# Causal masking of the query-side score maxima moved from TensorE into VectorE's reduction

A Trainium2 kernel in raw Bass, reviewed for correctness before it was run.

## The reference

~~~python
import numpy as np
import jax
import jax.numpy as jnp
def _softmax(x, axis=-1):
    return jax.nn.softmax(x, axis=axis)
def _gelu(x):
    return jax.nn.gelu(x, approximate=True)
def _silu(x):
    return jax.nn.silu(x)
def _sigmoid(x):
    return jax.nn.sigmoid(x)
def _layernorm(x, axis=-1, eps=1e-05):
    m = jnp.mean(x, axis=axis, keepdims=True)
    v = jnp.var(x, axis=axis, keepdims=True)
    return (x - m) / jnp.sqrt(v + eps)
def _scatter_add(tgt, idx, src, axis=0):
    return tgt.at[idx].add(src)
def _segment_sum(src, seg, n):
    return jax.ops.segment_sum(src, seg, n)
kernel_name = 'mk_early_fusion_d1_tok_img768_r4_f15a4a'
def setup_inputs(seed: int=0):
    np.random.seed(seed)
    _w = jnp.asarray
    def _rec_inputs():
        import jax
        import jax.numpy as jnp
        _rk = jax.random.key(seed)
        x = -9.30917e-05 + 1.0002 * jax.random.normal(jax.random.fold_in(_rk, 1), (64, 3, 224, 224), jnp.float32)
        txt = -0.000192023 + 1.00029 * jax.random.normal(jax.random.fold_in(_rk, 2), (64, 128, 192), jnp.float32)
        return (x, txt)
    x, txt = _rec_inputs()
    def _L0_tok_setup():
        import jax, jax.numpy as jnp
        import numpy as np
        PATCH = 16
        EPS = 1e-05
        def _shift(x, pad_spec):
            l, r, t, b = pad_spec
            H, W = (x.shape[2], x.shape[3])
            xp = jnp.pad(x, ((0, 0), (0, 0), (max(t, 0), max(b, 0)), (max(l, 0), max(r, 0))))
            h0 = -t if t < 0 else 0
            w0 = -l if l < 0 else 0
            return xp[:, :, h0:h0 + H, w0:w0 + W]
        key = jax.random.key(seed)
        k1, k2 = jax.random.split(key)
        B, C, H, Wd = (32, 3, 224, 224)
        patch_dim = PATCH * PATCH * 5 * C
        dim = 192
        x = jax.random.normal(k1, (B, C, H, Wd), dtype=jnp.float32)
        ln_gamma = jnp.ones((patch_dim,), dtype=jnp.float32)
        ln_beta = jnp.zeros((patch_dim,), dtype=jnp.float32)
        W = jax.random.normal(k2, (patch_dim, dim), dtype=jnp.float32) * patch_dim ** (-0.5)
        b = jnp.zeros((dim,), dtype=jnp.float32)
        return {'x': x, 'ln_gamma': ln_gamma, 'ln_beta': ln_beta, 'W': W, 'b': b}
    _L0_tok_all = _L0_tok_setup()
    _L0_tok_in = {k: v for k, v in _L0_tok_all.items() if k in ('ln_gamma', 'ln_beta', 'W', 'b')}
    del _L0_tok_all
    def _L0_attn_setup():
        import jax, jax.numpy as jnp
        import numpy as np
        N_HEAD = 12
        N_EMBD = 192
        BLOCK = 512
        THETA = 10000.0
        def _rope_tables(head_dim, end, theta=THETA):
            half = head_dim // 2
            freqs = 1.0 / theta ** (jnp.arange(0, head_dim, 2, dtype=jnp.float32) / head_dim)
            t = jnp.arange(end, dtype=jnp.float32)
            ang = jnp.outer(t, freqs)
            return (jnp.cos(ang), jnp.sin(ang))
        def _apply_rope(x, cos, sin):
            B, H, T, hd = x.shape
            xr = x.reshape(B, H, T, hd // 2, 2)
            x0, x1 = (xr[..., 0], xr[..., 1])
            c = cos[None, None, :T, :]
            s = sin[None, None, :T, :]
            o0 = x0 * c - x1 * s
            o1 = x0 * s + x1 * c
            return jnp.stack([o0, o1], axis=-1).reshape(B, H, T, hd)
        key = jax.random.key(seed)
        ks = jax.random.split(key, 9)
        B, T, C = (2, 512, N_EMBD)
        std = 0.02
        return {'x': jax.random.normal(ks[0], (B, T, C), jnp.float32), 'norm_scale': jnp.ones((C,), jnp.float32), 'norm_bias': jnp.zeros((C,), jnp.float32), 'W_attn': jax.random.normal(ks[1], (C, 3 * C), jnp.float32) * std, 'b_attn': jax.random.normal(ks[2], (3 * C,), jnp.float32) * std, 'W_proj': jax.random.normal(ks[3], (C, C), jnp.float32) * std, 'b_proj': jax.random.normal(ks[4], (C,), jnp.float32) * std, 'sinks': jax.random.normal(ks[5], (N_HEAD,), jnp.float32) * 0.5, 'rezero': jax.random.normal(ks[6], (1,), jnp.float32) * 0.1}
    _L0_attn_all = _L0_attn_setup()
    _L0_attn_in = {k: v for k, v in _L0_attn_all.items() if k in ('norm_scale', 'norm_bias', 'W_attn', 'b_attn', 'W_proj', 'b_proj', 'sinks', 'rezero')}
    del _L0_attn_all
    def _L0_ffn_setup():
        import jax, jax.numpy as jnp
        import numpy as np
        EPS_NORM = 1e-05
        RMS_EPS = 1e-05
        def _l2_normalize(v):
            n = jnp.sqrt(jnp.sum(v * v, axis=-1, keepdims=True))
            return v / jnp.maximum(n, EPS_NORM)
        def _rms_norm(x, weight, eps):
            ms = jnp.mean(x * x, axis=-1, keepdims=True)
            return x * jax.lax.rsqrt(ms + eps) * weight
        key = jax.random.key(seed)
        ks = jax.random.split(key, 6)
        B, T, D = (8, 1024, 192)
        S, F = (64, 768)
        x = jax.random.normal(ks[0], (B, T, D), dtype=jnp.float32)
        slots = 0.02 * jax.random.normal(ks[1], (S, D), dtype=jnp.float32)
        scale = jnp.ones((S,), dtype=jnp.float32)
        fc1_weight = 0.02 * jax.random.normal(ks[2], (S, D, F), dtype=jnp.float32)
        fc1_bias = jnp.zeros((S, F), dtype=jnp.float32)
        fc2_weight = 0.02 * jax.random.normal(ks[3], (S, F, D), dtype=jnp.float32)
        fc2_bias = jnp.zeros((S, D), dtype=jnp.float32)
        norm_weight = jnp.ones((D,), dtype=jnp.float32)
        return {'x': x, 'slots': slots, 'scale': scale, 'fc1_weight': fc1_weight, 'fc1_bias': fc1_bias, 'fc2_weight': fc2_weight, 'fc2_bias': fc2_bias, 'norm_weight': norm_weight}
    _L0_ffn_all = _L0_ffn_setup()
    _L0_ffn_in = {k: v for k, v in _L0_ffn_all.items() if k in ('slots', 'scale', 'fc1_weight', 'fc1_bias', 'fc2_weight', 'fc2_bias', 'norm_weight')}
    del _L0_ffn_all
    return {'x': x, 'txt': txt, 'L0_tok_ln_gamma': _L0_tok_in['ln_gamma'], 'L0_tok_ln_beta': _L0_tok_in['ln_beta'], 'L0_tok_W': _L0_tok_in['W'], 'L0_tok_b': _L0_tok_in['b'], 'L0_attn_norm_scale': _L0_attn_in['norm_scale'], 'L0_attn_norm_bias': _L0_attn_in['norm_bias'], 'L0_attn_W_attn': _L0_attn_in['W_attn'], 'L0_attn_b_attn': _L0_attn_in['b_attn'], 'L0_attn_W_proj': _L0_attn_in['W_proj'], 'L0_attn_b_proj': _L0_attn_in['b_proj'], 'L0_attn_sinks': _L0_attn_in['sinks'], 'L0_attn_rezero': _L0_attn_in['rezero'], 'L0_ffn_slots': _L0_ffn_in['slots'], 'L0_ffn_scale': _L0_ffn_in['scale'], 'L0_ffn_fc1_weight': _L0_ffn_in['fc1_weight'], 'L0_ffn_fc1_bias': _L0_ffn_in['fc1_bias'], 'L0_ffn_fc2_weight': _L0_ffn_in['fc2_weight'], 'L0_ffn_fc2_bias': _L0_ffn_in['fc2_bias'], 'L0_ffn_norm_weight': _L0_ffn_in['norm_weight']}
def reference(x, txt, L0_tok_ln_gamma, L0_tok_ln_beta, L0_tok_W, L0_tok_b, L0_attn_norm_scale, L0_attn_norm_bias, L0_attn_W_attn, L0_attn_b_attn, L0_attn_W_proj, L0_attn_b_proj, L0_attn_sinks, L0_attn_rezero, L0_ffn_slots, L0_ffn_scale, L0_ffn_fc1_weight, L0_ffn_fc1_bias, L0_ffn_fc2_weight, L0_ffn_fc2_bias, L0_ffn_norm_weight):
    import jax
    import jax.numpy as jnp
    def _L0_tok_ref(x, ln_gamma, ln_beta, W, b):
        import jax, jax.numpy as jnp
        import numpy as np
        PATCH = 16
        EPS = 1e-05
        def _shift(x, pad_spec):
            l, r, t, b = pad_spec
            H, W = (x.shape[2], x.shape[3])
            xp = jnp.pad(x, ((0, 0), (0, 0), (max(t, 0), max(b, 0)), (max(l, 0), max(r, 0))))
            h0 = -t if t < 0 else 0
            w0 = -l if l < 0 else 0
            return xp[:, :, h0:h0 + H, w0:w0 + W]
        shifts = [(1, -1, 0, 0), (-1, 1, 0, 0), (0, 0, 1, -1), (0, 0, -1, 1)]
        xs = jnp.concatenate([x] + [_shift(x, s) for s in shifts], axis=1)
        B, C5, H, Wd = xs.shape
        h, w = (H // PATCH, Wd // PATCH)
        t = xs.reshape(B, C5, h, PATCH, w, PATCH)
        t = t.transpose(0, 2, 4, 3, 5, 1)
        t = t.reshape(B, h * w, PATCH * PATCH * C5)
        mu = jnp.mean(t, axis=-1, keepdims=True)
        var = jnp.var(t, axis=-1, keepdims=True)
        tn = (t - mu) * jax.lax.rsqrt(var + EPS) * ln_gamma + ln_beta
        return jnp.einsum('bnp,pd->bnd', tn, W) + b
    def _L0_attn_ref(x, norm_scale, norm_bias, W_attn, b_attn, W_proj, b_proj, sinks, rezero):
        import jax, jax.numpy as jnp
        import numpy as np
        N_HEAD = 12
        N_EMBD = 192
        BLOCK = 512
        THETA = 10000.0
        def _rope_tables(head_dim, end, theta=THETA):
            half = head_dim // 2
            freqs = 1.0 / theta ** (jnp.arange(0, head_dim, 2, dtype=jnp.float32) / head_dim)
            t = jnp.arange(end, dtype=jnp.float32)
            ang = jnp.outer(t, freqs)
            return (jnp.cos(ang), jnp.sin(ang))
        def _apply_rope(x, cos, sin):
            B, H, T, hd = x.shape
            xr = x.reshape(B, H, T, hd // 2, 2)
            x0, x1 = (xr[..., 0], xr[..., 1])
            c = cos[None, None, :T, :]
            s = sin[None, None, :T, :]
            o0 = x0 * c - x1 * s
            o1 = x0 * s + x1 * c
            return jnp.stack([o0, o1], axis=-1).reshape(B, H, T, hd)
        B, T, C = x.shape
        H = N_HEAD
        hd = C // H
        xn = norm_scale * x + norm_bias
        qkv = xn @ W_attn + b_attn
        q, k, v = jnp.split(qkv, 3, axis=-1)
        q = q.reshape(B, T, H, hd).transpose(0, 2, 1, 3)
        k = k.reshape(B, T, H, hd).transpose(0, 2, 1, 3)
        v = v.reshape(B, T, H, hd).transpose(0, 2, 1, 3)
        cos, sin = _rope_tables(hd, T)
        q = _apply_rope(q, cos, sin)
        k = _apply_rope(k, cos, sin)
        scale = 1.0 / jnp.sqrt(jnp.float32(hd))
        att = jnp.einsum('bhqd,bhkd->bhqk', q, k) * scale
        causal = jnp.tril(jnp.ones((T, T), dtype=bool))
        att = jnp.where(causal[None, None], att, -jnp.inf)
        sink_col = jnp.broadcast_to(sinks.reshape(1, H, 1, 1), (B, H, T, 1))
        att = jnp.concatenate([sink_col, att], axis=-1)
        att = jax.nn.softmax(att, axis=-1)[..., 1:]
        y = jnp.einsum('bhqk,bhkd->bhqd', att, v)
        y = y.transpose(0, 2, 1, 3).reshape(B, T, C)
        y = (y @ W_proj + b_proj) * rezero
        return y
    def _L0_ffn_ref(x, slots, scale, fc1_weight, fc1_bias, fc2_weight, fc2_bias, norm_weight):
        import jax, jax.numpy as jnp
        import numpy as np
        EPS_NORM = 1e-05
        RMS_EPS = 1e-05
        def _l2_normalize(v):
            n = jnp.sqrt(jnp.sum(v * v, axis=-1, keepdims=True))
            return v / jnp.maximum(n, EPS_NORM)
        def _rms_norm(x, weight, eps):
            ms = jnp.mean(x * x, axis=-1, keepdims=True)
            return x * jax.lax.rsqrt(ms + eps) * weight
        xn = _rms_norm(x, norm_weight, RMS_EPS)
        tok = _l2_normalize(xn)
        sl = _l2_normalize(slots) * scale[:, None]
        logits = jnp.einsum('sd,btd->bst', sl, tok)
        dispatch_w = jax.nn.softmax(logits, axis=-1)
        combine_w = jax.nn.softmax(logits, axis=-2)
        y = jnp.einsum('btd,bst->bsd', xn, dispatch_w)
        y = jnp.einsum('sio,bsi->bso', fc1_weight, y) + fc1_bias
        y = jax.nn.gelu(y, approximate=False)
        y = jnp.einsum('sio,bsi->bso', fc2_weight, y) + fc2_bias
        out = jnp.einsum('bsd,bst->btd', y, combine_w)
        return out
    h = _L0_tok_ref(x, L0_tok_ln_gamma, L0_tok_ln_beta, L0_tok_W, L0_tok_b)
    h = jnp.concatenate([h, txt], axis=1)
    h = h + _L0_attn_ref(_layernorm(h, axis=-1), L0_attn_norm_scale, L0_attn_norm_bias, L0_attn_W_attn, L0_attn_b_attn, L0_attn_W_proj, L0_attn_b_proj, L0_attn_sinks, L0_attn_rezero)
    h = h + _L0_ffn_ref(_layernorm(h, axis=-1), L0_ffn_slots, L0_ffn_scale, L0_ffn_fc1_weight, L0_ffn_fc1_bias, L0_ffn_fc2_weight, L0_ffn_fc2_bias, L0_ffn_norm_weight)
    return h
_drawn_inputs = setup_inputs
def setup_inputs(seed=0):
    import zlib
    import numpy as np
    out = dict(_drawn_inputs(seed))
    spreads = {'L0_tok_ln_gamma': (1.0, 0.2),
     'L0_tok_ln_beta': (0.0, 0.1),
     'L0_tok_b': (0.0, 0.1),
     'L0_attn_norm_scale': (1.0, 0.6),
     'L0_attn_norm_bias': (0.0, 0.8),
     'L0_ffn_scale': (1.0, 0.6),
     'L0_ffn_fc1_bias': (0.0, 0.8),
     'L0_ffn_fc2_bias': (0.0, 0.711),
     'L0_ffn_norm_weight': (1.0, 0.6)}
    factors = {'L0_attn_W_attn': 8.0,
     'L0_attn_b_attn': 8.0,
     'L0_attn_W_proj': 8.0,
     'L0_attn_b_proj': 26.287,
     'L0_attn_sinks': 40.705,
     'L0_ffn_slots': 8.0,
     'L0_ffn_fc1_weight': 8.0,
     'L0_ffn_fc2_weight': 8.0}
    for name, (base, spread) in spreads.items():
        noise = np.random.default_rng([zlib.crc32(name.encode()), seed]).standard_normal(out[name].shape)
        drawn = base * np.exp(spread * noise) if base else spread * noise
        out[name] = jnp.asarray(drawn.astype(out[name].dtype))
    for name, factor in factors.items():
        out[name] = (out[name] * factor).astype(out[name].dtype)
    return out
~~~

## The kernel before

This version passed the check below.

Parts that the change does not touch are left out, as marked.

~~~python
from contextlib import ExitStack
import concourse.bass as bass
from concourse import mybir
F32 = mybir.dt.float32
BF16 = mybir.dt.bfloat16
ACT = mybir.ActivationFunctionType
ALU = mybir.AluOpType
AX = mybir.AxisListType
B = 64
C = 3
IMG = 224
PATCH = 16
GRID = IMG // PATCH
D = 192
HALF = D // 2
TXT = 128
PATCHES = GRID * GRID
T = PATCHES + TXT
TILE = PATCHES // 2
KP = PATCH * PATCH * 5 * C
ROWS = C * (PATCH + 2)
WIN2 = 9
EPS = 1e-5
NH = 12
HD = D // NH
PAIR = HD // 2
PARTS = 3
K_PART = [0, 0, 0, 1, 1, 2]
Q_PART = [0, 1, 2, 0, 1, 0]
SLOTS = len(K_PART)
SINK_ROW = SLOTS * HD
MAX_ROW = SINK_ROW + PARTS
STACK = MAX_ROW + PARTS
KEYS = T + 1
KTILES = [(0, 128, 0), (128, 128, 127), (256, KEYS - 256, 255)]
QTILES = [(0, 68), (68, 128), (196, 128)]
TTILES = [(0, TILE), (TILE, TILE), (2 * TILE, TXT)]
GROUPS = [(TILE, 0, 2), (TXT, 2, 3)]
STRIP = 32
EMBED_AT = [0, 5, 1, 0, 2, 0, 0, 0, 1, 0, 0, 4,
            1, 1, 1, 1, 1, 0, 0, 0, 0, 0, 0, 0]
EXPC = 295
MASKED = -1e30
NS = 64
F = 768
FC = F // 128
SQ, SE = 2, 2
GROUP = 4
SC, BK4, BK5, BK6, BK7 = 0, 4, 5, 6, 7
def early_fusion_kernel(nc, x, txt, gamma, beta, W, bias, nscale, nbias, Wa, ba, Wproj, bp, sinks, rezero, slots, scale,
                        fc1, b1, fc2, b2, nw, ident_c, causal_c, cos_c, sin_c, mult_c, out):
    wscr = nc.dram_tensor("centred_weights", (KP, D), F32, kind="Internal").ap()
    himg = nc.dram_tensor("residual_image", (B // GROUP, TILE, GROUP, 2, D), F32, kind="Internal").ap()
    htxt = nc.dram_tensor("residual_text", (B // GROUP, TXT, GROUP, D), F32, kind="Internal").ap()
    cscr = nc.dram_tensor("combine_weights", (B // GROUP, 2, NS, GROUP // 2, T), F32, kind="Internal").ap()
    oscr = nc.dram_tensor("expert_outputs", (B, NS, D), F32, kind="Internal").ap()
    with ExitStack() as ctx:
        def sb(name, shape, dt=F32, c=ctx):
            return c.enter_context(nc.sbuf_tensor(name, shape, dt))
        ps = ctx.enter_context(nc.psum_tensor("ps", [128, 8, 512], F32))
        ident = sb("ident", [128, 128])
        y_all = sb("y_all", [HALF + 1, 2, NS, B])
        with ExitStack() as layers:
            window_w = sb("window_w", [2 * ROWS, WIN2, D + 1], F32, layers)
            hb = sb("hb", [128, D], F32, layers)
            wqk = sb("wqk", [HALF + 1, 2, SQ * SE, HALF], F32, layers)
            wv = sb("wv", [HALF + 1, 2, D], F32, layers)
            wp = sb("wp", [HALF + 1, 2, D], F32, layers)
            nwb = sb("nwb", [128, D], F32, layers)
            slots_t = sb("slots_t", [HALF, 2, NS], F32, layers)
            sink_p = sb("sink_p", [1, PARTS, NH], BF16, layers)
            ident_b = sb("ident_b", [128, 128], BF16, layers)
            causal = sb("causal", [128, 128], BF16, layers)
            cos_t = sb("cos_t", [HALF, T], F32, layers)
            sin_t = sb("sin_t", [HALF, T], F32, layers)
            KN = KP // 128
            LOADS = 27
            with ExitStack() as work:
                def tmp(name, shape, dt=F32):
                    return work.enter_context(nc.sbuf_tensor(name, shape, dt))
                def sem(name):
                    return work.enter_context(nc.semaphore(name))
                wn = tmp("wn", [128, KN, D])
                gm, bt = tmp("gm", [128, KN]), tmp("bt", [128, KN])
                wmean = tmp("wmean", [128, 128])
                biasb = tmp("biasb", [128, D])
                wa = tmp("wa", [HALF, 2, 3 * D])
                ns, nb = tmp("ns", [HALF, 2]), tmp("nb", [HALF, 2])
                bar = tmp("bar", [1, 3 * D])
                brow = tmp("brow", [1, SQ * SE, HALF])
                bvrow = tmp("bvrow", [1, D])
                rz = tmp("rz", [HALF + 1, 1])
                sl, slsq = tmp("sl", [NS, D]), tmp("slsq", [NS, D])
                scl, sn = tmp("scl", [NS, 1]), tmp("sn", [NS, 1])
                half_c = tmp("half_c", [NS, 1])
                sink_r = tmp("sink_r", [1, NH])
                sink_rest = tmp("sink_rest", [1, NH])
                causal_f = tmp("causal_f", [128, 128])
                shifted = [tmp(f"shifted{s}", [ROWS, PATCH, D]) for s in range(5)]
                acc = tmp("acc", [ROWS, PATCH + 2, D])
# ... lines 101 to 106 left out
                with nc.Block() as block:
                    @block.sync
                    def _(sp):
                        loads = [
# ... lines 111 to 120 left out
                            (sl[:], slots),
                            (scl[:], scale.rearrange("(s o) -> s o", o=1)),
                            (sink_r[:], row(sinks)),
                            (ident[:], ident_c), (causal_f[:], causal_c),
                            (cos_t[:], cos_c), (sin_t[:], sin_c),
                        ]
# ... lines 127 to 162 left out
                        sp.dma_start(wv[HALF:HALF + 1, 0], bvrow[:]).then_inc(placed, 16)
                        sp.wait_ge(placed, 64)
                    @block.gpsimd
                    def _(pool):
                        pool.memset(wmean[:], 1.0 / KP)
                        pool.memset(half_c[:], 0.5)
                        for s in range(5):
                            pool.memset(shifted[s][:], 0.0)
                        pool.memset(acc[:], 0.0).then_inc(zeroed, 1)
                        pool.drain().then_inc(zeroed, 1)
                        pool.wait_ge(slot_sq, 1)
                        pool.tensor_tensor(sn[:], sn[:], half_c[:], ALU.pow).then_inc(slot_norm, 1)
                    @block.vector
                    def _(dve):
                        dve.wait_ge(loaded, 16 * LOADS)
                        dve.tensor_tensor_reduce(out=slsq[:], in0=sl[:], in1=sl[:], scale=1.0, scalar=0.0, op0=ALU.mult,
                                                 op1=ALU.add, accum_out=sn[:]).then_inc(slot_sq, 1)
                        dve.tensor_scalar(wp[:, 0, :], wp[:, 0, :], rz[:, 0:1], None, ALU.mult)
                        dve.tensor_scalar(wp[0:HALF, 1, :], wp[0:HALF, 1, :], rz[0:HALF, 0:1], None, ALU.mult)
                        dve.tensor_copy(ident_b[:], ident[:])
                        dve.tensor_copy(causal[:], causal_f[:])
                        dve.wait_ge(sums, 1)
                        dve.tensor_tensor(hb[:], ps[:, 0, 0:D], biasb[:], ALU.add)
                        dve.tensor_tensor(wn[:], wn[:], gm[:].unsqueeze(2).broadcast_to((128, KN, D)), ALU.mult
                                          ).then_inc(scaled, 1)
                        dve.wait_ge(slot_norm, 1)
                        dve.tensor_scalar(sn[:], sn[:], 1e-5, None, ALU.max)
                        dve.drain()
                        dve.reciprocal(sn[:], sn[:])
                        dve.drain()
                        dve.tensor_scalar(sl[:], sl[:], sn[:, 0:1], scl[:, 0:1], ALU.mult, ALU.mult).then_inc(slot_ready, 1)
                        dve.wait_ge(bias_mm, 1)
                        dve.tensor_tensor(bar[:, 0:512], ps[0:1, 2, :], bar[:, 0:512], ALU.add)
                        dve.tensor_tensor(bar[:, 512:3 * D], ps[0:1, 3, 0:3 * D - 512], bar[:, 512:3 * D], ALU.add)
                        for c in range(2):
                            dve.tensor_scalar(wa[:, c, :], wa[:, c, :], ns[:, c:c + 1], None, ALU.mult)
                        dve.drain()
                        for side in range(2):
                            k = 0.25 if side == 0 else 1.0
                            for e in range(2):
                                for c in range(2):
                                    src = wa[:, c, D * side:D * side + D].rearrange("p (h i e) -> p i h e", h=NH, e=2)[:, :, :, e]
                                    dve.tensor_scalar(wqk[0:HALF, c, 2 * side + e, :].rearrange("p (i h) -> p i h", h=NH),
# ... lines 206 to 223 left out
                        dve.wait_ge(shifts_in, 16 * 17)
                        for s, col in ((0, 1), (1, 0), (2, 2), (3, 1), (4, 1)):
                            dve.drain()
                            last = dve.tensor_tensor(acc[:, col:col + PATCH], acc[:, col:col + PATCH], shifted[s][:], ALU.add)
                        last.then_inc(window_sum, 1)
                    @block.tensor
                    def _(pe):
# ... lines 231 to 250 left out
            with ExitStack() as work:
                def tmp(name, shape, dt=F32):
                    return work.enter_context(nc.sbuf_tensor(name, shape, dt))
                xw = tmp("xw", [2 * ROWS, GRID, IMG])
                xw_cols = xw[:].rearrange("p i (j w) -> p (i j) w", w=PATCH)[:, :, 0:WIN2]
                xp = tmp("xp", [2 * ROWS, WIN2, PATCHES])
                strips, per_strip = tmp("strips", [128, PATCHES]), tmp("per_strip", [128, 1])
                xsq = tmp("xsq", [2 * ROWS, WIN2, PATCHES])
                h_new = [tmp(f"h_new{i}", [128, 3, D]) for i in range(2)]
                h_held = tmp("h_held", [128, 3, D])
                h1 = tmp("h1", [128, 3, D])
                xhat = tmp("xhat", [128, 3, D])
                z = tmp("z", [128, 3, D])
                ynorm = xhat
                xt = tmp("xt", [HALF + 1, 2, KEYS])
                zt = tmp("zt", [HALF, 2, T])
                yt = tmp("yt", [HALF + 1, 2, T])
                by_cos, by_sin = tmp("by_cos", [HALF, SQ, SE, T]), tmp("by_sin", [HALF, SQ, SE, T])
                rot = tmp("rot", [HALF, SQ, SE, T])
                rest = by_cos
                part = [tmp(f"part{i}", [HALF, SQ, SE, T], BF16) for i in range(PARTS)]
                kst = [tmp(f"kst{i}", [128, NH, 3 * 128], BF16) for i in range(2)]
                qst = [tmp(f"qst{i}", [128, NH, T], BF16) for i in range(2)]
                vaug = [tmp(f"vaug{i}", [128, 3, NH, STRIP]) for i in range(2)]
                prob = tmp("prob", [128, 8, 2 * EXPC])
                yraw = tmp("yraw", [128, 3, T])
                negmax, mrest = tmp("negmax", [128, 3, NH]), tmp("mrest", [128, 3, NH // 2])
                mpart = [tmp(f"mpart{g}", [128, 3, PARTS, NH // 2], BF16) for g in range(2)]
                mt = [tmp(f"mt{g}", [PARTS * NH // 2, T], BF16) for g in range(2)]
                rden = tmp("rden", [128, 3, NH])
                stat1, rstd1 = tmp("stat1", [TILE, 4]), tmp("rstd1", [TILE, 2])
                bn, mv1, mv2 = tmp("bn", [128, 3, 6]), tmp("mv1", [128, 3, 2]), tmp("mv2", [128, 3, 2])
                bn2 = tmp("bn2", [128, 3, 6])
                rstd2 = tmp("rstd2", [128, 3])
                zss, alpha, beta_t = tmp("zss", [128, 3]), tmp("alpha", [128, 3]), tmp("beta_t", [128, 3])
                pw = tmp("pw", [128, 3])
                neg_half, pos_half, neg_one, eps = (tmp(n, [128, 3]) for n in ("neg_half", "pos_half", "neg_one", "eps"))
                zero = tmp("zero", [128, 3, NH // 2])
                logit, lexp = tmp("logit", [128, 3, NS]), tmp("lexp", [128, 3, NS])
                lmax, lsum, lrec = tmp("lmax", [128, 3]), tmp("lsum", [128, 3]), tmp("lrec", [128, 3])
                comb = tmp("comb", [NS, T])
                dexp, dmax, dsum, drec = tmp("dexp", [NS, T]), tmp("dmax", [NS, 1]), tmp("dsum", [NS, 1]), tmp("drec", [NS, 1])
                disp = tmp("disp", [128, 3, NS])
                class Signal:
                    def __init__(self, name, per):
                        self.sem, self.per = work.enter_context(nc.semaphore(name)), per
                    def wait(self, engine, batch, k=None, apart=False):
                        k = self.per if k is None else k
                        if isinstance(batch, int):
# ... lines 300 to 343 left out
                prepared, sinks_in = (work.enter_context(nc.semaphore(n)) for n in ("prepared", "sinks_in"))
                with nc.Block() as block:
                    @block.vector
                    def _(dve):
                        for i in range(2):
                            dve.memset(kst[i][SINK_ROW:128], 1.0)
                            dve.memset(kst[i][0:SINK_ROW, :, KEYS:3 * 128], 0.0)
                            dve.memset(kst[i][0:SINK_ROW, :, 0:1], 0.0)
                            dve.memset(vaug[i][:], 0.0)
                        for t in (xw, xt, *h_new, mv1, mv2, negmax, zss, stat1):
                            dve.memset(t[:], 0.0)
                        dve.memset(neg_half[:], -0.5)
# ... lines 356 to 363 left out
                        for i in range(2):
                            dve.memset(vaug[i][:, :, :, HD:HD + 1], 1.0)
                            dve.memset(kst[i][SINK_ROW:MAX_ROW], 0.0)
                        dve.memset(xt[HALF:HALF + 1, 0, 1:KEYS], 1.0)
                        dve.drain().then_inc(prepared, 1)
                    @block.gpsimd
                    def _(pool):
                        for i in range(2):
                            pool.drain()
                            pool.memset(qst[i][SINK_ROW:128], 1.0)
                        pool.drain()
                        pool.memset(yt[HALF:HALF + 1, 0], 1.0)
# ... lines 376 to 378 left out
                    def _(sp):
                        sp.wait_ge(prepared, 1)
                        for i in range(2):
                            sp.dma_start(kst[i][SINK_ROW:MAX_ROW, :, 0:1], sink_p[:],
                                         allow_slow_non_contiguous=True).then_inc(sinks_in, 16)
                        sp.wait_ge(sinks_in, 32)
# ... lines 385 to 391 left out
                def _(sp):
# ... lines 393 to 407 left out
                    def stack(b, i, p, side):
                        st, which = ((qst[i], Q_PART), (kst[i], K_PART))[side]
                        for slot in range(SLOTS):
                            if which[slot] == p:
                                for e in range(SE):
                                    rows = slice(SE * slot + e, SINK_ROW, SE * SLOTS)
                                    dst = st[rows] if side == 0 else st[rows, :, 1:KEYS]
                                    sp.dma_start(dst, part[p][:, side, e, :]).then_inc(stack_in.sem, 16)
                    def step(b, i):
# ... lines 417 to 457 left out
                def _(pe):
# ... lines 459 to 478 left out
                                           skip_group_check=True)
                        if q == WIN2 - 1:
                            mm.then_inc(strips_mm.sem, 1)
                    def square_sums(b):
                        strips_ready.wait(pe, b)
                        for half in range(2):
                            col = 2 * (D + 1) + half
                            mm = pe.matmul(ps[0:TILE, BK7, col:col + 1], strips[:, TILE * half:TILE * (half + 1)],
                                           per_strip[:], start=True, stop=True)
                        mm.then_inc(squares_mm.sem, 1)
                    def scores(b, i, h):
                        bank = SC + 2 * (h % 2)
                        if h == 0:
                            stack_in.wait(pe, b)
                        if h < 2:
                            rope_ready.wait(pe, b + 1, h + 1)
                        else:
                            max_ready.wait(pe, b, h - 1)
                        for q, bk, col in ((2, bank, 0), (0, bank + 1, 0), (1, bank + 1, QTILES[0][1] + 1)):
                            q0, nq = QTILES[q]
                            keys = q0 + nq + 1
                            pe.matmul(ps[0:nq, bk, col:col + keys], qst[i][0:MAX_ROW, h, q0:q0 + nq],
                                      kst[i][0:MAX_ROW, h, 0:keys], start=True, stop=False)
                            mm = pe.matmul(ps[0:nq, bk, col + q0 + 1:col + keys], ident_b[:, 0:nq], causal[:, 0:nq],
                                           start=False, stop=True)
                        mm.then_inc(s_mm.sem, 1)
                    def scores_t(b, i, h):
                        bank = SC + 2 * (h % 2)
                        if h in (0, NH // 2):
                            max_in[h // (NH // 2)].wait(pe, b)
                        if h < 2:
                            max_ready.wait(pe, b, NH - 1 + h)
                        else:
                            exp_ready.wait(pe, b, h - 1)
                        k0, k1, k2 = (kst[i][0:STACK, h, 128 * k:128 * (k + 1)] for k in range(3))
                        q = qst[i][0:STACK, h]
                        n0 = T - EXPC
                        c1, c2 = n0, n0 + T - KTILES[1][2]
                        pe.matmul(ps[:, bank, 0:EXPC], k0, q[:, 0:EXPC], start=True, stop=False)
                        pe.matmul(ps[:, bank, 0:127], causal[:], ident_b[:, 1:128], start=False, stop=True)
                        pe.matmul(ps[:, bank + 1, 0:n0], k0, q[:, EXPC:T], start=True, stop=True)
                        pe.matmul(ps[:, bank + 1, c1:c2], k1, q[:, KTILES[1][2]:T], start=True, stop=False)
                        pe.matmul(ps[:, bank + 1, c1:c1 + 128], causal[:], ident_b[:], start=False, stop=True)
                        pe.matmul(ps[:, bank + 1, c2:EXPC], k2, q[:, KTILES[2][2]:T], start=True, stop=False)
                        pe.matmul(ps[:, bank + 1, c2:EXPC], causal[:], ident_b[:, 0:EXPC - c2], start=False,
                                  stop=True).then_inc(st_mm.sem, 1)
                    def values(b, i, g, k):
                        if k == 0:
# ... lines 527 to 530 left out
                            else:
                                pv_ready.wait(pe, b, g)
                        _, nk, q0 = KTILES[k]
                        col = sum(T - KTILES[n][2] for n in range(k))
                        for s in range(4):
                            h = 4 * g + s
                            mm = pe.matmul(ps[STRIP * s:STRIP * (s + 1), BK6, q0:T], vaug[i][0:nk, k, h, :],
                                           prob[0:nk, h % 8, col:col + T - q0], start=(k == 0), stop=(k == 2),
                                           skip_group_check=True)
                        if k == 2:
# ... lines 541 to 556 left out
                    def maxima(b, g):
                        for q, (q0, nq) in enumerate(QTILES):
                            mm = pe.transpose(ps[0:PARTS * NH // 2, (BK6, BK5)[g], :].bitcast(BF16)[:, q0:q0 + nq],
                                              mpart[g][0:nq, q].rearrange("p a h -> p (a h)"), ident_b[0:nq, 0:nq])
                        mm.then_inc(mt_mm.sem, 1)
                    def step(b, i):
# ... lines 563 to 642 left out
                        def project(side, e):
# ... lines 644 to 647 left out
                            for c in range(2):
                                k = HALF + 1 - c
                                mm = pe.matmul(ps[0:HALF, SC + 2 * side + e, 0:T], wqk[0:k, c, 2 * side + e, :],
                                               xt[0:k, c, 1:KEYS], start=(c == 0), stop=(c == 1))
                            if e == 1:
                                mm.then_inc(qk_mm.sem, 1)
# ... lines 654 to 686 left out
                def _(act):
# ... lines 688 to 696 left out
                    def store_maxima(b, i, g):
                        mt_ready[g].wait(act, b)
                        st_mm.wait(act, b - 2)
                        act.dma_start(qst[i][MAX_ROW:STACK, NH // 2 * g:NH // 2 * (g + 1), :], mt[g][:]
                            ).then_inc(max_in[g].sem, 16)
                    def step(b, i):
# ... lines 703 to 712 left out
                        if moe:
# ... lines 714 to 716 left out
                            for t, (_, nt) in enumerate(TTILES):
                                if t > 0:
                                    act.drain()
                                last = fn(lexp[0:nt].rearrange("p t s -> p (t s)"), z[0:nt, t, :], ACT.Square,
                                          accum_out=zss[0:nt, t:t + 1])
                            last.then_inc(zs_ready.sem, 1)
                        if moe:
                            zt_mm.wait(act, b - 1)
# ... lines 725 to 732 left out
                        if moe:
                            l_mm.wait(act, b - 1)
                            beta_ready.wait(act, b - 1)
                            for t, (_, nt) in enumerate(TTILES):
                                last = fn(logit[0:nt, t, :], ps[0:nt, BK5, NS * t:NS * (t + 1)], ACT.Copy,
                                          scale=beta_t[0:nt, t:t + 1])
                            last.then_inc(l_scaled.sem, 1)
                        if att:
                            mt_mm.wait(act, b, 1)
# ... lines 742 to 745 left out
                        if moe:
                            lmax_ready.wait(act, b - 1)
                            for t, (_, nt) in enumerate(TTILES):
                                last = fn(lexp[0:nt, t, :], logit[0:nt, t, :], ACT.Exp, bias=lmax[0:nt, t:t + 1],
                                          accum_out=lsum[0:nt, t:t + 1])
                            last.then_inc(ce_ready.sem, 1)
                        if moe:
                            dmax_ready.wait(act, b - 1)
                            fn(dexp[:], ps[0:NS, BK6, 0:T], ACT.Exp, bias=dmax[:, 0:1],
                               accum_out=dsum[:, 0:1]).then_inc(de_ready.sem, 1)
                        for h in range(NH):
                            if att:
# ... lines 758 to 777 left out
                            if front and h == 11:
                                xt_mm.wait(act, b + 2)
                                v_mm.wait(act, b + 1)
                                fn(xt[0:HALF, 0, 1:KEYS], ps[0:HALF, BK4, 0:T], ACT.Copy)
                                fn(xt[0:HALF, 1, 1:KEYS], ps[0:HALF, BK7, 0:T], ACT.Copy).then_inc(xt_ready.sem, 1)
                        if att:
                            heads_out(b, 2)
# ... lines 785 to 800 left out
                        fn(yraw[:, g, :], ps[:, BK6, 0:T], ACT.Copy).then_inc(pv_ready.sem, 1)
                    run(step, act)
                @block.vector
                def _(dve):
                    def norm_stats(src, bnt, mv):
                        for t, (_, nt) in enumerate(TTILES):
                            dve.bn_stats(bnt[0:nt, t, :], src[0:nt, t, :])
                        dve.drain()
                        for t, (_, nt) in enumerate(TTILES):
                            last = dve.bn_aggr(mv[0:nt, t, :], bnt[0:nt, t, :])
                        return last
                    def step(b, i):
                        moe, att, front = has(b - 1), has(b), has(b + 2)
                        for h in range(NH):
                            if att:
                                bank = SC + 2 * (h % 2)
                                if h == 0:
                                    mpart_ready.wait(dve, b - 1)
                                s_mm.wait(dve, b, h + 1)
                                for q, bk, col in ((2, bank, 0), (0, bank + 1, 0), (1, bank + 1, QTILES[0][1] + 1)):
                                    q0, nq = QTILES[q]
                                    last = dve.tensor_reduce(negmax[0:nq, q, h:h + 1], ps[0:nq, bk, col:col + q0 + nq + 1],
                                                             AX.X, ALU.max, negate=True)
                                last.then_inc(max_ready.sem, 1)
                            if moe and h == 1:
                                ln2_ready.wait(dve, b - 1)
                                ym_mm.wait(dve, b - 2)
                                zs_ready.wait(dve, b - 2)
                                for t, (_, nt) in enumerate(TTILES):
                                    last = dve.scalar_tensor_tensor(out=z[0:nt, t], in0=h1[0:nt, t], scalar=mv2[0:nt, t, 0:1],
                                                                    in1=nwb[0:nt], op0=ALU.subtract, op1=ALU.mult)
                                last.then_inc(z_ready.sem, 1)
                            if moe and h == 9:
                                l_scaled.wait(dve, b - 1)
                                for n, t0, t1 in GROUPS:
                                    last = dve.tensor_reduce(lmax[0:n, t0:t1], logit[0:n, t0:t1], AX.X, ALU.max, negate=True)
                                last.then_inc(lmax_ready.sem, 1)
                        if moe:
                            lt_mm.wait(dve, b - 1)
                            dve.tensor_reduce(dmax[:], ps[0:NS, BK6, 0:T], AX.X, ALU.max, negate=True
                                ).then_inc(dmax_ready.sem, 1)
                        if att:
                            mt_mm.wait(dve, b, 2)
                            max_in[1].wait(dve, b - 1)
                            dve.tensor_copy(mt[1][:], ps[0:PARTS * NH // 2, BK5, :].bitcast(BF16)[:, 0:T]
                                ).then_inc(mt_ready[1].sem, 1)
                        if moe:
# ... lines 848 to 850 left out
                            for n, t0, t1 in GROUPS:
                                last = dve.tensor_tensor(lexp[0:n, t0:t1], lexp[0:n, t0:t1], lrec[0:n, t0:t1].unsqueeze(
                                    2).broadcast_to((n, t1 - t0, NS)), ALU.mult)
                            last.then_inc(c_ready.sem, 1)
                        if moe:
                            de_ready.wait(dve, b - 1)
# ... lines 857 to 867 left out
                        if front:
                            rstd1_ready.wait(dve, b + 2)
                            held.wait(dve, b)
                            for t in range(2):
                                dve.scalar_tensor_tensor(out=h_new[i][0:TILE, t], in0=ps[0:TILE, BK7, (D + 1) * t:(D + 1) * t + D],
                                                         scalar=rstd1[:, t:t + 1], in1=hb[0:TILE], op0=ALU.mult, op1=ALU.add)
                            dve.drain()
                            txt_in.wait(dve, b + 2)
                            rstd2_ready.wait(dve, b + 1)
                            norm_stats(h_new[i], bn, mv1).then_inc(ln1_ready.sem, 1)
                        if moe:
                            d_mm.wait(dve, b - 1)
                            for n, t0, t1 in GROUPS:
                                last = dve.tensor_tensor(disp[0:n, t0:t1], ps[0:n, BK4, NS * t0:NS * t1].rearrange(
                                    "p (t s) -> p t s", s=NS), alpha[0:n, t0:t1].unsqueeze(2).broadcast_to(
                                    (n, t1 - t0, NS)), ALU.mult)
                            last.then_inc(dp_ready.sem, 1)
                        if front:
                            rstd2_ready.wait(dve, b + 2)
                            xt_mm.wait(dve, b + 1)
                            for t, (_, nt) in enumerate(TTILES):
                                last = dve.tensor_scalar(xhat[0:nt, t], h_new[i][0:nt, t], mv1[0:nt, t, 0:1],
                                                         rstd2[0:nt, t:t + 1], ALU.subtract, ALU.mult)
                            last.then_inc(xhat_ready.sem, 1)
                        if att:
                            for t, (_, nt) in enumerate(TTILES):
# ... lines 894 to 900 left out
                        if front:
                            for side in range(2):
# ... lines 903 to 906 left out
                                for table, dst in ((cos_t, by_cos), (sin_t, by_sin)):
                                    last = dve.tensor_tensor(dst[:, side], ps[0:HALF, SC + 2 * side:SC + 2 * side + 2, 0:T],
                                                             table[:].unsqueeze(1).broadcast_to((HALF, SE, T)), ALU.mult)
                                last.then_inc(rope_ready.sem, 1)
                        if att:
                            proj_mm.wait(dve, b)
                            held.wait(dve, b)
                            h_out.wait(dve, b - 1)
                            dve.tensor_tensor(h1[0:TILE, 0:2], ps[0:TILE, BK5, 0:2 * D].rearrange("p (t d) -> p t d", t=2),
                                              h_held[0:TILE, 0:2], ALU.add)
                            dve.tensor_tensor(h1[:, 2], ps[:, BK7, 0:D], h_held[:, 2], ALU.add).then_inc(h1_ready.sem, 1)
                            beta_ready.wait(dve, b - 1, apart=True)
                            dve.drain()
# ... lines 920 to 922 left out
                def _(pool):
# ... lines 924 to 926 left out
                    def maxima_parts(b, g):
                        six = negmax[:, :, NH // 2 * g:NH // 2 * (g + 1)]
                        max_ready.wait(pool, b, NH // 2 * (g + 1))
                        mt_mm.wait(pool, b - 1, g + 1)
                        pool.tensor_tensor(mpart[g][:, :, 0], six, zero[:], ALU.add)
                        pool.drain()
                        pool.tensor_tensor(mrest[:], six, mpart[g][:, :, 0], ALU.subtract)
# ... lines 934 to 939 left out
                    def step(b, i):
# ... lines 941 to 946 left out
                        if moe:
                            ln2_ready.wait(pool, b - 1)
                            dp_ready.wait(pool, b - 2)
                            var = mv2[:, :, 1]
                            pool.tensor_tensor(alpha[:], var, eps[:], ALU.add)
                            power(alpha[:], alpha[:], neg_half[:])
                            pool.drain()
# ... lines 954 to 956 left out
                            pool.drain()
                            pool.tensor_scalar(pw[:], pw[:], EPS, 1.0, ALU.add, ALU.mult)
                            power(pw[:], pw[:], neg_half[:])
                            pool.drain()
# ... lines 961 to 965 left out
                            pool.drain()
                            pool.tensor_scalar(pw[:], pw[:], 1e-5, 0.0, ALU.max, ALU.add)
                            power(pw[:], pw[:], neg_one[:])
                            pool.drain()
# ... lines 970 to 980 left out
                        if front:
# ... lines 982 to 985 left out
                            pool.drain()
                            pool.tensor_scalar(rstd1[:], rstd1[:], 0.0, EPS, ALU.max, ALU.add)
                            power(rstd1[:], rstd1[:], neg_half[0:TILE, 0:2]).then_inc(rstd1_ready.sem, 1)
                            ln1_ready.wait(pool, b + 2)
                            pool.tensor_tensor(rstd2[:], mv1[:, :, 1], eps[:], ALU.add)
                            power(rstd2[:], rstd2[:], neg_half[:]).then_inc(rstd2_ready.sem, 1)
                            for side in range(2):
                                rope_ready.wait(pool, b + 2, side + 1)
                                pool.tensor_tensor(rot[:, side, 0], by_cos[:, side, 0], by_sin[:, side, 1], ALU.subtract)
                                pool.tensor_tensor(rot[:, side, 1], by_sin[:, side, 0], by_cos[:, side, 1], ALU.add
                                                   ).then_inc(rot_ready.sem, 1)
                    run(step, pool)
        with ExitStack() as work:
            def tiles(name, shape, n):
                return [work.enter_context(nc.sbuf_tensor(f"{name}{i}", shape, F32)) for i in range(n)]
            def sems(name, n):
                return [work.enter_context(nc.semaphore(f"{name}{i}")) for i in range(n)]
            PAIRS, NPAIR, FH = 4, NS // 2, F // 2
# ... lines 1004 to 1008 left out
            b2_in, up_mm, gelu_ready, turn_mm, turned, down_mm, pair_ready = (work.enter_context(nc.semaphore(n)) for n in (
                "b2_in", "up_mm", "gelu_ready", "turn_mm", "turned", "down_mm", "pair_ready"))
            BUFS, NGROUP = 4, B // GROUP
            DUO = GROUP // 2
# ... lines 1013 to 1015 left out
            zeroed, mix_mm, summed = (work.enter_context(nc.semaphore(n)) for n in ("ow_zeroed", "mix_mm", "summed"))
# ... lines 1017 to 1152 left out
            def _(dve):
# ... lines 1154 to 1169 left out
                for g in range(NGROUP):
                    k = g % BUFS
                    dve.wait_ge(in_sem[k], 96 * (g // BUFS + 1))
                    for q in range(DUO):
# ... lines 1174 to 1179 left out
                        held_t = h_t[k][:, 2 * q:2 * q + 2]
                        dve.tensor_tensor(held_t, sums[2], held_t, ALU.add).then_inc(summed, 1)
_INS = ['x', 'txt', 'L0_tok_ln_gamma', 'L0_tok_ln_beta', 'L0_tok_W', 'L0_tok_b', 'L0_attn_norm_scale',
        'L0_attn_norm_bias', 'L0_attn_W_attn', 'L0_attn_b_attn', 'L0_attn_W_proj', 'L0_attn_b_proj', 'L0_attn_sinks',
# ... lines 1184 to 1204 left out
def kernel(**inputs):
# ... lines 1206 to 1210 left out
    for name, a in [(n, inputs[n]) for n in _INS] + list(_constants().items()):
        a = _np.ascontiguousarray(a)
        arrays[f"in_{name}_dram"] = a
        args.append(nc.dram_tensor(f"in_{name}_dram", a.shape, mybir.dt.from_np(a.dtype), kind="ExternalInput").ap())
    args.append(nc.dram_tensor("out_0_dram", (B, T, D), F32, kind="ExternalOutput").ap())
# ... lines 1216 to 1219 left out
~~~

## The change

The query-major scores are needed only for their row maxima, so the causal mask does not have to be accumulated into PSUM by a second matmul per query tile. The change builds one fp32 mask strip, `late`, of zeros followed by the causal block. A window of it, offset by the query tile's start, is added while VectorE reduces. One `tensor_tensor_reduce` with scale -1 and a min gives the negated masked maximum directly, which takes three small matmuls per head off TensorE.

~~~diff
--- before.py
+++ after.py
@@ -70,8 +70,9 @@
             slots_t = sb("slots_t", [HALF, 2, NS], F32, layers)
             sink_p = sb("sink_p", [1, PARTS, NH], BF16, layers)
             ident_b = sb("ident_b", [128, 128], BF16, layers)
             causal = sb("causal", [128, 128], BF16, layers)
+            late = sb("late", [128, KEYS], F32, layers)
             cos_t = sb("cos_t", [HALF, T], F32, layers)
             sin_t = sb("sin_t", [HALF, T], F32, layers)
             KN = KP // 128
             LOADS = 27
@@ -180,8 +181,10 @@
                         dve.tensor_scalar(wp[:, 0, :], wp[:, 0, :], rz[:, 0:1], None, ALU.mult)
                         dve.tensor_scalar(wp[0:HALF, 1, :], wp[0:HALF, 1, :], rz[0:HALF, 0:1], None, ALU.mult)
                         dve.tensor_copy(ident_b[:], ident[:])
                         dve.tensor_copy(causal[:], causal_f[:])
+                        dve.memset(late[:, 0:KEYS - 128], 0.0)
+                        dve.tensor_copy(late[:, KEYS - 128:KEYS], causal_f[:])
                         dve.wait_ge(sums, 1)
                         dve.tensor_tensor(hb[:], ps[:, 0, 0:D], biasb[:], ALU.add)
                         dve.tensor_tensor(wn[:], wn[:], gm[:].unsqueeze(2).broadcast_to((128, KN, D)), ALU.mult
                                           ).then_inc(scaled, 1)
@@ -273,8 +276,9 @@
                 qst = [tmp(f"qst{i}", [128, NH, T], BF16) for i in range(2)]
                 vaug = [tmp(f"vaug{i}", [128, 3, NH, STRIP]) for i in range(2)]
                 prob = tmp("prob", [128, 8, 2 * EXPC])
                 yraw = tmp("yraw", [128, 3, T])
+                masked = tmp("masked", [128, KEYS])
                 negmax, mrest = tmp("negmax", [128, 3, NH]), tmp("mrest", [128, 3, NH // 2])
                 mpart = [tmp(f"mpart{g}", [128, 3, PARTS, NH // 2], BF16) for g in range(2)]
                 mt = [tmp(f"mt{g}", [PARTS * NH // 2, T], BF16) for g in range(2)]
                 rden = tmp("rden", [128, 3, NH])
@@ -496,12 +500,10 @@
                             max_ready.wait(pe, b, h - 1)
                         for q, bk, col in ((2, bank, 0), (0, bank + 1, 0), (1, bank + 1, QTILES[0][1] + 1)):
                             q0, nq = QTILES[q]
                             keys = q0 + nq + 1
-                            pe.matmul(ps[0:nq, bk, col:col + keys], qst[i][0:MAX_ROW, h, q0:q0 + nq],
-                                      kst[i][0:MAX_ROW, h, 0:keys], start=True, stop=False)
-                            mm = pe.matmul(ps[0:nq, bk, col + q0 + 1:col + keys], ident_b[:, 0:nq], causal[:, 0:nq],
-                                           start=False, stop=True)
+                            mm = pe.matmul(ps[0:nq, bk, col:col + keys], qst[i][0:MAX_ROW, h, q0:q0 + nq],
+                                           kst[i][0:MAX_ROW, h, 0:keys], start=True, stop=True)
                         mm.then_inc(s_mm.sem, 1)
                     def scores_t(b, i, h):
                         bank = SC + 2 * (h % 2)
                         if h in (0, NH // 2):
@@ -818,10 +820,13 @@
                                     mpart_ready.wait(dve, b - 1)
                                 s_mm.wait(dve, b, h + 1)
                                 for q, bk, col in ((2, bank, 0), (0, bank + 1, 0), (1, bank + 1, QTILES[0][1] + 1)):
                                     q0, nq = QTILES[q]
-                                    last = dve.tensor_reduce(negmax[0:nq, q, h:h + 1], ps[0:nq, bk, col:col + q0 + nq + 1],
-                                                             AX.X, ALU.max, negate=True)
+                                    keys, gone = q0 + nq + 1, KEYS - 129 - q0
+                                    last = dve.tensor_tensor_reduce(
+                                        out=masked[0:nq, 0:keys], in0=ps[0:nq, bk, col:col + keys],
+                                        in1=late[0:nq, gone:gone + keys], scale=-1.0, scalar=-MASKED, op0=ALU.add, op1=ALU.min,
+                                        accum_out=negmax[0:nq, q, h:h + 1])
                                 last.then_inc(max_ready.sem, 1)
                             if moe and h == 1:
                                 ln2_ready.wait(dve, b - 1)
                                 ym_mm.wait(dve, b - 2)
~~~

## The check

The check is the build for the chip, then a run in the instruction-level simulator with its race detector on. The run must end, and the outputs must be finite and agree with the reference within bounds. The ways it can end:

A. it passes
B. a data race: two accesses to the same memory (SBUF, PSUM or DRAM) that nothing orders, a PSUM bank conflict among them
C. a semaphore race: a wait that different increments can meet, or an increment or clear that is not ordered with a wait and can change what the wait sees
D. deadlock or hang: instructions wait on each other for ever, whether the build finds the cycle, the simulator stops, or the run times out
E. NaN or inf turns up in an output or on the way
F. wrong values: finite, but they differ from the reference by more than the check allows
G. a read of memory that was never written or still holds another tile's data, or an access out of bounds
H. the build refuses the kernel: no space, an operand or instruction that the hardware rules do not allow, or a check of the builder such as low-precision accumulation
I. the chip stops the program with an error

## The review, before the run

**Mask window.** With T = 324 and KEYS = 325, `late` is zero in columns 0–196 and causal in 197–324. For the tiles (q0, nq) = (196,128), (68,128), (0,68), `gone` is 0, 128, 196 and `keys` is 325, 197, 69. The windows are 0–325, 128–325 and 196–265, all inside `late`. The causal block must start at score column q0+1, and `gone + q0 + 1` is 197 each time. The removed matmul produced `causal[m, n]` from that same column, so the orientation is unchanged. Safe.

**Reduction.** Reading the call as min over -(score + late), seeded with `-MASKED` = 1e30, the result is the negated maximum. Unmasked entries add 0 and are negated exactly. Masked ones become about 1e30 and lose to the sink and diagonal columns. This relies on `scale` applying after `op0`. The set-up call uses scale 1.0, so it does not settle that. Everything stays finite.

**PSUM.** Each score group is now a single matmul with `start=True, stop=True`. Tiles 0 and 1 share `bank + 1` at columns 0–68 and 69–265. The second start clears written-bits but not data, and nothing accumulates there afterwards. One operand is in PSUM and one in SBUF, which VectorE allows. Safe.

**Semaphores.** `s_mm` is still raised once per head by the last matmul, and `max_ready` once per head by the last reduction. Head h+2 reuses the bank after `max_ready.wait(pe, b, h - 1)`, as before. Counts are unchanged, so no new wait cycle. `negmax` columns stay separate, and `mpart_ready.wait(dve, b - 1)` still protects their reuse.

**`late` initialisation.** The memset and copy cover disjoint columns. The copy follows `dve.wait_ge(loaded, 16 * LOADS)`. The next block reads it, as it reads `causal`. Safe.

**Space.** `late` and `masked` add 1300 bytes per partition each. Summing the visible tiles of the second block with the persistent ones gives about 199.8 KB, against about 197.2 KB before. The SBUF page of the Trainium skill gives about 208 KiB usable (212,992 bytes), so it fits.

**`masked`, the place that deserves the least trust.** `tensor_reduce` wrote only `negmax`. The new instruction also writes a full elementwise result, and all three tiles use one scratch: `out=masked[0:nq, 0:keys]`. The writes are [0:128, 0:325], then [0:68, 0:69], then [0:128, 0:197]. They overlap on partitions 0–67, columns 0–68, and the first and third overlap on 128 × 197 elements.

Nothing stands between the three instructions: no `dve.drain()`, no semaphore wait. Nobody reads `masked`, so values cannot suffer, but these are write-after-write accesses to the same bytes.

Between heads, `s_mm.wait(dve, b, h + 1)` does not close the gap. PE's scores for head h wait for `max_ready` only through head h-2. Head h-1's last write to `masked` is therefore not ordered before head h's first. `masked` is written 36 times per batch.

Queue order alone appears not to be enough for this kernel. On ScalarE, three `ACT.Square` instructions dump into the same `lexp[0:nt]`, and the code separates them with `if t > 0: act.drain()`. The `ACT.Exp` loop, with the same kind of `accum_out` but disjoint `lexp[0:nt, t, :]`, has no drain. The difference is exactly the overlapping discarded output.

The "VectorE: DVE Perf Modes" page of the Trainium skill says the automatic pipeline flush between VectorE operations is not a data-visibility fence. Its measurements are read-after-write, but a detector that asks for explicit ordering would apply the same rule here. No visible VectorE code in the earlier version overwrites a scratch back to back, so its pass gives no cover. A separate scratch per tile would remove the overlap within a head, but reuse across heads would still need ordering.

The case for passing is that VectorE is in order and the detector may accept two writes from one engine. The `lexp` drain argues against that.

Chances: A 24%, B 64%, C 1%, D 1%, E 1%, F 3%, G 1%, H 4%, I 1%.

Forecast: B

## The result

The version failed with a data race.

~~~text
RaceCondition: Single-core race (core 0)
WRITE(masked) without proper synchronization with prior op WRITE(masked) which is DVE instruction #109, but this WRITE is only synchronized with DVE instructions through #106.
Prior Instruction I-31780 : DVE TENSOR_TENSOR_REDUCE_ADD_MIN wait:S[s_mm]>=1 out=[dt.float32@masked_set:[[325, 128], [1, 325]], dt.float32@negmax_set+24:[[36, 128], [1, 1]]] in=[dt.float32@ps_set:[[4096, 128], [1, 325]], dt.float32@late_set:[[325, 128], [1, 325]], 1000000000000000000000000000000, -1] isa_opcode=174 verify=True op_name=TENSOR_TENSOR_REDUCE_ADD_MIN rd1_en=True subdim=0 shape=CustomDveShape.TTSS imm2=0.0 row=2 perf_max=0 stateful=False 
Current Instruction I-31781 : DVE TENSOR_TENSOR_REDUCE_ADD_MIN out=[dt.float32@masked_set:[[325, 68], [1, 69]], dt.float32@negmax_set:[[36, 68], [1, 1]]] in=[dt.float32@ps_set+512:[[4096, 68], [1, 69]], dt.float32@late_set+196:[[325, 68], [1, 69]], 1000000000000000000000000000000, -1] isa_opcode=174 verify=True op_name=TENSOR_TENSOR_REDUCE_ADD_MIN rd1_en=True subdim=0 shape=CustomDveShape.TTSS imm2=0.0 row=2 perf_max=0 stateful=False 
~~~

## The repair

A later version passed the same check. Against the failing version:

~~~diff
--- before.py
+++ after.py
@@ -271,19 +271,18 @@
                 by_cos, by_sin = tmp("by_cos", [HALF, SQ, SE, T]), tmp("by_sin", [HALF, SQ, SE, T])
                 rot = tmp("rot", [HALF, SQ, SE, T])
                 rest = by_cos
                 part = [tmp(f"part{i}", [HALF, SQ, SE, T], BF16) for i in range(PARTS)]
                 kst = [tmp(f"kst{i}", [128, NH, 3 * 128], BF16) for i in range(2)]
                 qst = [tmp(f"qst{i}", [128, NH, T], BF16) for i in range(2)]
                 vaug = [tmp(f"vaug{i}", [128, 3, NH, STRIP]) for i in range(2)]
                 prob = tmp("prob", [128, 8, 2 * EXPC])
                 yraw = tmp("yraw", [128, 3, T])
-                masked = tmp("masked", [128, KEYS])
                 negmax, mrest = tmp("negmax", [128, 3, NH]), tmp("mrest", [128, 3, NH // 2])
                 mpart = [tmp(f"mpart{g}", [128, 3, PARTS, NH // 2], BF16) for g in range(2)]
                 mt = [tmp(f"mt{g}", [PARTS * NH // 2, T], BF16) for g in range(2)]
                 rden = tmp("rden", [128, 3, NH])
                 stat1, rstd1 = tmp("stat1", [TILE, 4]), tmp("rstd1", [TILE, 2])
                 bn, mv1, mv2 = tmp("bn", [128, 3, 6]), tmp("mv1", [128, 3, 2]), tmp("mv2", [128, 3, 2])
                 bn2 = tmp("bn2", [128, 3, 6])
                 rstd2 = tmp("rstd2", [128, 3])
                 zss, alpha, beta_t = tmp("zss", [128, 3]), tmp("alpha", [128, 3]), tmp("beta_t", [128, 3])
@@ -817,19 +816,19 @@
                             if att:
                                 bank = SC + 2 * (h % 2)
                                 if h == 0:
                                     mpart_ready.wait(dve, b - 1)
                                 s_mm.wait(dve, b, h + 1)
                                 for q, bk, col in ((2, bank, 0), (0, bank + 1, 0), (1, bank + 1, QTILES[0][1] + 1)):
                                     q0, nq = QTILES[q]
                                     keys, gone = q0 + nq + 1, KEYS - 129 - q0
                                     last = dve.tensor_tensor_reduce(
-                                        out=masked[0:nq, 0:keys], in0=ps[0:nq, bk, col:col + keys],
+                                        out=ps[0:nq, bk, col:col + keys], in0=ps[0:nq, bk, col:col + keys],
                                         in1=late[0:nq, gone:gone + keys], scale=-1.0, scalar=-MASKED, op0=ALU.add, op1=ALU.min,
                                         accum_out=negmax[0:nq, q, h:h + 1])
                                 last.then_inc(max_ready.sem, 1)
                             if moe and h == 1:
                                 ln2_ready.wait(dve, b - 1)
                                 ym_mm.wait(dve, b - 2)
                                 zs_ready.wait(dve, b - 2)
                                 for t, (_, nt) in enumerate(TTILES):
                                     last = dve.scalar_tensor_tensor(out=z[0:nt, t], in0=h1[0:nt, t], scalar=mv2[0:nt, t, 0:1],
~~~

## Which parts matter

Each of these was run through the same check:

- only the part of the repair at lines 826 to 826 (from `out=masked[0:nq, 0:keys], in0=ps[0:nq, bk, col:col + keys],`) of the failing version: passed the check

## Why

**The fault.** The mask now rides on VectorE's reduction, and `tensor_tensor_reduce` writes a full elementwise result besides its accumulator. All three query tiles of every head send that unwanted result to one scratch: `out=masked[0:nq, 0:keys]`. Within a head no drain and no semaphore wait separates the three instructions. The old `tensor_reduce` had only `negmax` as output, in a separate column per tile and head, so within a batch it did not overwrite itself.

**The message, with numbers.** `negmax` is [128, 3, 12], so an offset is 12q + h.

- The prior instruction writes `negmax_set+24`, which is q = 2, h = 0. It waits for `S[s_mm]>=1` and writes 325 columns of `masked` on 128 partitions.
- The current instruction writes `negmax_set` at offset 0, which is q = 0, h = 0. It writes 69 columns on 68 partitions and carries no wait. Its mask operand is at `late_set+196`, and `gone` = 325 - 129 - 0 = 196.

These are the first and second trips of the q loop in the first head. Their writes overlap on partitions 0–67, columns 0–68. The prior write is DVE instruction #109, and the tool knows the current one to be ordered only behind #106. Program order on VectorE does not count as synchronization between these two writes for this detector.

The third trip, q = 1, writes 197 columns on 128 partitions and overlaps both earlier writes. The message names only the first pair.

**Across heads.** PE's `scores` for head h ≥ 2 waits with `max_ready.wait(pe, b, h - 1)`, which covers heads 0 to h-2. DVE then waits for `s_mm`. By these waits head h is ordered behind head h-2, not behind h-1, yet consecutive heads share `masked`.

**What cures it.** The run of parts decides: the line `out=ps[0:nq, bk, col:col + keys], in0=ps[0:nq, bk, col:col + keys],` passes alone. The discarded result now overwrites the scores just read.

- Within a head the three ranges are disjoint: tile 2 has `bank`, tile 0 has columns 0–68 of `bank + 1`, and tile 1 has columns 69–265.
- Consecutive heads use different bank pairs through `h % 2`.
- Head h+2 returns to the pair only after DVE has raised `max_ready`, PE has waited for it and rewritten the scores, and DVE has waited for `s_mm`. For h from 0 to 9 that chain is in the printed lines.

The overlap is therefore removed, not hidden. The overwritten scores are not needed: `scores_t` computes its own with `start=True` matmuls. The output is fp32, which the PSUM page of the Trainium skill allows VectorE to write.

Deleting `masked = tmp("masked", [128, KEYS])` only frees an unused buffer and has nothing to do with the race.

**What remains open.** Keeping `masked` with a `dve.drain()` before each reduction is another candidate, not run. The repaired versions passed, so the mask window and the placing of `scale=-1.0` after the add give values within bounds.

## On a chip

No run on a chip is shown. In the printed code no visible instruction reads `masked`, so the order in which dead bytes land cannot change a result, and the `negmax` outputs are separate columns. This rests on the code; the skill's VectorE page measures stale same-engine reads after writes, not harm from two writes to bytes that nobody reads.

## The review in hindsight

The review was right. The deciding step was to ask what the new instruction writes that the old one did not, and to lay the three ranges of `masked` over one another. It then compared ScalarE's `lexp` dumps, which carry `if t > 0: act.drain()`, with the `ACT.Exp` loop, which writes disjoint ranges without a drain.

It also checked whether `s_mm` could order one head behind the last and found that it reaches only head h-2. That is why it saw that a scratch per tile would not be enough.

One piece of evidence was passed over. VectorE's own set-up code places `dve.drain()` before each `tensor_tensor` that accumulates into `acc`, and between the steps on `sn`. Those cases also involve a read after a write, so they are weaker than `lexp` on the exact point. Still, they show on the same engine that in these places the kernel does not lean on queue order, and they might have supported a somewhat firmer chance than 64%.

## What to carry to other kernels

When a reduction is replaced by an instruction that also writes an elementwise result, treat the discarded output as a real write: find its range on every trip and what orders it against the trip before. The race detector objected here to two overlapping writes from one engine with no wait or drain between them, although nobody reads the bytes; a wait between them helps only if it orders the second write behind the first. When choosing a place for such a result, look for a buffer whose ranges are disjoint between trips and whose reuse an existing semaphore chain already orders, as the score banks were here, and check that nothing still needs its old contents and that the engine may write that dtype there.
